# A change to a kernel

A Trainium2 kernel in raw Bass. Each change is traced through the code before it is run; then its result is given, and at the end why.

## The inputs

From the reference program:

~~~python
kernel_name = 'mk_xattn_seq_d1_seqx_r8_ac7d20'
_drawn_inputs = setup_inputs
def setup_inputs(seed: int=0):
    np.random.seed(seed)
    _w = jnp.asarray
    def _rec_inputs():
        import jax
        import jax.numpy as jnp
        _rk = jax.random.key(seed)
        x = -0.0002928 + 1 * jax.random.normal(jax.random.fold_in(_rk, 1), (16, 64, 256), jnp.float32)
        _lenS = 64 - jax.random.randint(jax.random.fold_in(_rk, 7), (16,), 0, max(1, 64 // 4) + 1, jnp.int32)
        _lenS2 = 64 - jax.random.randint(jax.random.fold_in(_rk, 8), (16,), 0, max(1, 64 // 4) + 1, jnp.int32)
        _ctx_2048P = jax.random.normal(jax.random.fold_in(_rk, 11), (16, 16, 256), jnp.float32)
        _ctx_2048c = jax.random.dirichlet(jax.random.fold_in(_rk, 511), 0.3 * jnp.ones((16,), jnp.float32), (16, 64))
        _ctx_2048t = jnp.einsum('bsk,bkd->bsd', _ctx_2048c, _ctx_2048P)
        _ctx_2048t = _ctx_2048t * jax.lax.rsqrt(jnp.mean(jnp.square(_ctx_2048t)) + 1e-12) * 0.953939
        ctx_2048 = -1.39393e-06 + 0.999914 * (_ctx_2048t + 0.3 * jax.random.normal(jax.random.fold_in(_rk, 611), (16, 64, 256), jnp.float32))
        return (x, ctx_2048)
    x, ctx_2048 = _rec_inputs()
    def _L0_xattn_setup():
        import jax, jax.numpy as jnp
        import numpy as np
        N, C, S, S2, H, CTX = (4, 64, 256, 256, 8, 64)
        EPS = 1e-05
        key = jax.random.key(seed)
        ks = jax.random.split(key, 6)
        sd = lambda fan: 1.0 / np.sqrt(fan)
        return {'input': jax.random.normal(ks[0], (N, C, S), jnp.float32), 'context': jax.random.normal(ks[1], (N, CTX, S2), jnp.float32), 'gamma': jnp.ones((C,), jnp.float32), 'beta': jnp.zeros((C,), jnp.float32), 'Wq': jax.random.normal(ks[2], (C * H, C), jnp.float32) * sd(C), 'bq': jnp.zeros((C * H,), jnp.float32), 'Wkv': jax.random.normal(ks[3], (C * H * 2, CTX), jnp.float32) * sd(CTX), 'bkv': jnp.zeros((C * H * 2,), jnp.float32), 'Wo': jax.random.normal(ks[4], (C, C * H), jnp.float32) * sd(C * H), 'bo': jnp.zeros((C,), jnp.float32)}
    _L0_xattn_all = _L0_xattn_setup()
    _L0_xattn_in = {k: v for k, v in _L0_xattn_all.items() if k in ('gamma', 'beta', 'Wq', 'bq', 'Wkv', 'bkv', 'Wo', 'bo')}
    del _L0_xattn_all
    return {'x': x, 'ctx_2048': ctx_2048, 'L0_xattn_gamma': _L0_xattn_in['gamma'], 'L0_xattn_beta': _L0_xattn_in['beta'], 'L0_xattn_Wq': _L0_xattn_in['Wq'], 'L0_xattn_bq': _L0_xattn_in['bq'], 'L0_xattn_Wkv': _L0_xattn_in['Wkv'], 'L0_xattn_bkv': _L0_xattn_in['bkv'], 'L0_xattn_Wo': _L0_xattn_in['Wo'], 'L0_xattn_bo': _L0_xattn_in['bo']}
def setup_inputs(seed=0):
    import zlib
    import numpy as np
    out = dict(_drawn_inputs(seed))
    spreads = {'L0_xattn_gamma': (1.0, 0.2),
     'L0_xattn_beta': (0.0, 0.1),
     'L0_xattn_bq': (0.0, 0.1),
     'L0_xattn_bkv': (0.0, 0.1),
     'L0_xattn_bo': (0.0, 0.1)}
    factors = {}
    for name, (base, spread) in spreads.items():
        noise = np.random.default_rng([zlib.crc32(name.encode()), seed]).standard_normal(out[name].shape)
        drawn = base * np.exp(spread * noise) if base else spread * noise
        out[name] = jnp.asarray(drawn.astype(out[name].dtype))
    for name, factor in factors.items():
        out[name] = (out[name] * factor).astype(out[name].dtype)
    return out
~~~

## The kernel

This version passes the check below. Parts that the changes do not touch are left out, as marked.

~~~python
import concourse.bass as bass
import concourse.mybir as mybir
from concourse.alu_op_type import AluOpType as ALU
from contextlib import ExitStack
N, C, S, H = 16, 64, 256, 8
P = 128
KT = S // P
PAIRS = H // 2
EPS = 1e-5
DIRECT = 2
LO_ON_VECTOR = tuple(range(N * H - 11, N * H, 2))
# ... lines 12 to 18 stand in the diff
W_BO = W_BV + H
W_GAMMA, W_BETA = W_BO + 1, W_BO + 2
W_COLS = W_BETA + 1
def xattn_program(nc, x_in, x_tiles_in, ctx_in, ctx_flat_in, wq_in, wk_in, w_in, out):
    fp32, fp32r, fp16 = mybir.dt.float32, mybir.dt.float32r, mybir.dt.float16
    ACT = mybir.ActivationFunctionType
    X = mybir.AxisListType.X
    stack = ExitStack()
    with stack:
        def sb(name, shape, dt):
            return stack.enter_context(nc.sbuf_tensor(name, shape, dt))
        def ps(name, shape):
            return stack.enter_context(nc.psum_tensor(name, shape, fp32))
        def sem(name):
            return stack.enter_context(nc.semaphore(name))
        x_raw = sb("x_raw", [C, N, S], fp32)
        ctx_raw = sb("ctx_raw", [P, N, S], fp32)
        w_sb = sb("w_sb", [P, W_COLS], fp32)
        xn = sb("xn", [C, N, S], fp32)
        x_all = sb("x_all", [P, N, S], fp32r)
        c_all = sb("c_all", [P, N, S], fp32r)
        a_hi = sb("a_hi", [P, H, 2 * C], fp32r)
        a_lo = sb("a_lo", [P, H, 2 * C], fp32r)
        b_w = sb("b_w", [P, 2, H * C], fp32r)
        bo2 = sb("bo2", [P, 1], fp32)
        x_res = sb("x_res", [P, N, P], fp32)
        x_seq = sb("x_seq", [P, 2, 2, S], fp32r)
# ... lines 46 to 49 left out
        t_a = sb("t_a", [P, 2, H, S], fp32r)
        t_b = sb("t_b", [P, 2, H, S], fp32r)
# ... lines 52 to 58 stand in the diff
        p_lo = sb("p_lo", [P, 4, KT, S], fp16)
        inv_sum = sb("inv_sum", [P, 2, 4], fp32)
        z_n = sb("z_n", [P, 2, KT, H * C], fp32)
        ctx_spread = z_n[:].rearrange("p q t k -> p (q t k)")
# ... lines 63 to 72 left out
        var = sb("var", [P, N], fp32)
        root = sb("root", [P, N], fp32)
# ... lines 75 to 81 stand in the diff
        top = sb("top", [1, 2], fp32)
        warm = sb("warm", [1, 1], fp32)
        u_bound = sb("u_bound", [1, 1], fp32)
        u_unscale = sb("u_unscale", [P, 1], fp32)
        u_scale = sb("u_scale", [P, 1], fp32)
        ps_max = ps("ps_max", [P, 2, KT * S])
        ps_sc = ps("ps_sc", [P, 2, KT * S])
        ps_z = ps("ps_z", [P, 2, 512])
        ps_t = ps("ps_t", [P, 2 * S])
# ... lines 91 to 106 stand in the diff
        dma_cmax = [sem(f"dma_cmax{b}") for b in range(2)]
        dma_cseq = [sem(f"dma_cseq{b}") for b in range(2)]
        dma_negmax = [sem(f"dma_negmax{b}") for b in range(2)]
        dma_out = [sem(f"dma_out{b}") for b in range(2)]
        pe_t, pe_s1, pe_s2, pe_av = sem("pe_t"), sem("pe_s1"), sem("pe_s2"), sem("pe_av")
        pe_u, pe_mt, pe_y = sem("pe_u"), sem("pe_mt"), sem("pe_y")
        act_thi, act_phi, act_p = sem("act_thi"), sem("act_phi"), sem("act_p")
        dve_tlo, dve_max, dve_inv, dve_zn = sem("dve_tlo"), sem("dve_max"), sem("dve_inv"), sem("dve_zn")
        dve_ulo, dve_y = sem("dve_ulo"), sem("dve_y")
        act_uhi, act_mt = sem("act_uhi"), sem("act_mt")
        pool_plo, pool_z4, dve_z2, pool_z1 = sem("pool_plo"), sem("pool_z4"), sem("dve_z2"), sem("pool_z1")
        block = stack.enter_context(nc.Block())
        def need(eng, s, count):
            if not (isinstance(count, int) and count <= 0):
                eng.wait_ge(s, count)
        def at(n, h, shift):
            dn, head = divmod(h + shift, H)
            seq = n + dn
            if isinstance(seq, int) and not 0 <= seq < N:
                return None
            return seq, dn, head
        def peeled_step(n, h, at_n, at_h):
# ... lines 129 to 138 stand in the diff
            i = m * H + head
            by_vector = sum(j <= i for j in LO_ON_VECTOR) if isinstance(i, int) else 0
            if isinstance(i, int) and i in LO_ON_VECTOR:
                eng.wait_ge(dve_plo, by_vector)
            else:
                need(eng, pool_plo, i + 1 - by_vector)
        def t_banks(turn):
# ... lines 146 to 189 stand in the diff
            def step(n, half, par, h):
                if h == 3 and (e := at(n, 0, -2 * H)):
                    m, dn, _ = e
                    need(sp, dve_y, m + 1)
                    sp.dma_start(out[:, bass.ds(m, 1), :], x_res[:, bass.ds(m, 1), :]).then_inc(dma_out[par], 16)
                if h == 1 and (e := at(n, 0, H)):
# ... lines 196 to 203 stand in the diff
                    m, dn, _ = e
# ... lines 205 to 214 stand in the diff
                if h == 6 and (e := at(n, 0, H)):
                    m, dn, _ = e
                    q = (par + dn) % 2
# ... lines 218 to 224 stand in the diff
        def _(pe):
            mm = nc.tensor.matmul
            def products_a(bank):
                for h in range(bank * H // 2, (bank + 1) * H // 2):
                    col = h % (H // 2) * 2 * C
                    last = mm(ps_max[:, bank, col:col + 2 * C].rearrange("p (d c) -> p d c", d=2), wq_bq[:, h, :],
                              wk_sb[:, h:h + 1, :].broadcast_to([C, 2, C]), start=True, stop=True)
                last.then_inc(pe_a, 1)
# ... lines 233 to 236 left out
            pe.wait_ge(dve_stats, N)
            for a in range(2):
                last = mm(ps_m[:, a * N:(a + 1) * N], mean_w[:], stats[:, :, 1 + 3 * a], start=True, stop=True)
# ... lines 240 to 259 stand in the diff
                    m, dn, first = e
                    q, bank = (par + dn) % 2, first // 2 % 2
                    if first == 0:
                        need(pe, dve_ulo, 2 * (m + 1))
                    need(pe, dve_zn, m * PAIRS + first // 2 - 1)
                    if isinstance(m, int):
                        lo_done(pe, m, first)
                    lo_done(pe, m, first + 1)
                    for head in (first, first + 1):
                        buf = head % 4
                        for qt in range(KT):
                            qs = slice(qt * P, (qt + 1) * P)
                            z0 = (qt * 2 + head % 2) * Z_W
                            for kt in range(KT):
# ... lines 274 to 276 left out
                                last = mm(ps_z[:, bank, z0:z0 + Z_W], p_lo[:, buf, kt, qs], u_h, start=False, stop=(kt == KT - 1))
                        last.then_inc(pe_av, 1)
                if h % 2 == 0 and (e := at(n, h, T_AHEAD)):
# ... lines 280 to 294 left out
                    for k in range(2):
                        mm(bank[:, k * S:(k + 1) * S], a_hi[:, head + k, :], x_seq[:, q, 0, :], start=True, stop=False)
                        last = mm(bank[:, k * S:(k + 1) * S], a_lo[:, head + k, :], x_seq[:, q, 1, :], start=False, stop=True)
                    last.then_inc(pe_t, 1)
                if e := at(n, h, 0):
# ... lines 300 to 310 left out
                    for kt in range(KT):
                        keys = slice(kt * P, (kt + 1) * P)
                        mm(ps_sc[:, bank, kt * S:(kt + 1) * S], c_seq[:, par, 0, keys], t_a[:, par, head, :], start=True, stop=False)
                        last = mm(ps_sc[:, bank, kt * S:(kt + 1) * S], c_seq[0:C + 1, par, 1, keys], t_b[0:C + 1, par, head, :],
                                  start=False, stop=True)
                    last.then_inc(pe_s2, 1)
                if e := at(n, h, MAX_AHEAD):
                    m, dn, head = e
# ... lines 319 to 325 stand in the diff
                            need(pe, dma_cmax[q], 16 * (fills(half, par, dn) - 1))
# ... lines 327 to 332 stand in the diff
                    last.then_inc(pe_s1, 1)
                if h == 1 and (e := at(n, 0, -2 * H)):
                    m, dn, _ = e
# ... lines 336 to 339 left out
                    if at(n, 0, 0):
                        need(pe, dve_ulo, 2 * (n + 1))
                    nc.tensor.transpose(ps_m[:, 0:P], z_1[:].rearrange("p t c -> p (t c)"), ident[:]).then_inc(pe_y, 1)
                if e := u_step(n, h):
# ... lines 344 to 383 stand in the diff
                def hi(to, rows):
                    nc.scalar.activation(to[:, bank * H // 2:(bank + 1) * H // 2, :].rearrange("p h c -> p (h c)"), ps_max[rows, bank, :],
                                         ACT.Copy, scale=C ** -0.5).then_inc(act_ahi, 1)
                act.wait_ge(pe_a, bank + 1)
# ... lines 388 to 417 stand in the diff
                    need(act, pe_t, m * PAIRS + head // 2 + 1)
                    need(act, pe_s2, (m - 2) * H + head + 2)
                    nc.scalar.activation(t_a[:, (par + dn) % 2, head:head + 2, :].rearrange("p h s -> p (h s)"),
                                         t_bank(m * PAIRS + head // 2), ACT.Copy).then_inc(act_thi, 1)
                if e := at(n, h, 0):
                    m, dn, head = e
                    buf = head % 4
                    scores = ps_sc[:, head % 2, :]
                    need(act, pe_s2, m * H + head + 1)
                    need(act, pe_av, m * H + head - 3)
                    nc.scalar.activation(p_hi[:, buf, :, :].rearrange("p t s -> p (t s)"), scores, ACT.Exp).then_inc(act_phi, 1)
                    lo_done(act, m, head - 2)
                    nc.scalar.activation(p_full[:, head % 2, :], scores, ACT.Exp).then_inc(act_p, 1)
                if e := u_step(n, h):
                    m, dn, kt = e
                    q = (par + dn) % 2
                    need(act, pe_u, 2 * m + kt + 1)
                    need(act, pe_av, (m - 1) * H)
                    if isinstance(m, int):
                        need(act, pool_u1, 1)
                    nc.scalar.activation(u_hi[:, q, kt, :, 0:C], ps_m[:].rearrange("p (h c) -> p h c", h=H), ACT.Copy).then_inc(act_uhi, 1)
                if h == 5 and (e := at(n, 0, H)):
                    m, dn, _ = e
                    q = (par + dn) % 2
# ... lines 442 to 450 stand in the diff
            nc.gpsimd.memset(mean_w[:], 1.0 / (2 * P)).then_inc(pool_const, 1)
            nc.gpsimd.memset(ones_row[:], 1.0).then_inc(pool_const, 1)
# ... lines 453 to 456 left out
            nc.gpsimd.memset(a_lo[C:P].bitcast(fp32), 0.0).then_inc(pool_a0, 1)
# ... lines 458 to 492 stand in the diff
                    need(pool, act_p, m * H + head + 1)
                    need(pool, pe_av, m * H + head - 3)
                    nc.gpsimd.tensor_tensor(p_lo[:, buf, :, :].rearrange("p t s -> p (t s)"), p_full[:, head % 2, :],
                                            p_hi[:, buf, :, :].rearrange("p t s -> p (t s)"), ALU.subtract).then_inc(pool_plo, 1)
                if h == 3 and (e := at(n, 0, -H)) and not last_sequence(e[0]):
                    m, dn, _ = e
                    z = z_n[:, (par + dn) % 2, :, :]
                    need(pool, dve_zn, (m + 1) * PAIRS)
                    need(pool, dve_z2, m)
                    nc.gpsimd.tensor_tensor(z_4[:], z[:, :, 0:4 * C], z[:, :, 4 * C:8 * C], ALU.add).then_inc(pool_z4, 1)
                if h == 6 and (e := at(n, 0, -H)) and not last_sequence(e[0]):
                    m, dn, _ = e
# ... lines 505 to 511 stand in the diff
            def chain(instruction):
# ... lines 513 to 528 stand in the diff
                    heads = slice(bank * H // 2, (bank + 1) * H // 2)
                    nc.vector.scalar_tensor_tensor(out=a_lo[to, heads, :].rearrange("p h c -> p (h c)"), in0=ps_max[to, bank, :],
                                                   scalar=C ** -0.5, in1=hi[:, heads, :].bitcast(fp32).rearrange("p h c -> p (h c)"),
                                                   op0=ALU.mult, op1=ALU.subtract).then_inc(dve_alo, 1)
            nc.vector.memset(x_seq[C:P, :, 1, :].bitcast(fp32), 1.0).then_inc(dve_ones, 1)
            nc.vector.memset(c_seq[C:P, :, 1, :].bitcast(fp32), 1.0).then_inc(dve_ones, 1)
            nc.vector.memset(b_w[C:P, 1, :].bitcast(fp32), 0.0).then_inc(dve_ones, 1)
            for n in range(N):
                if n % CHUNK == 0:
                    dve.wait_ge(dma_xt[n // CHUNK], 16)
                nc.vector.bn_stats(stats[:, n, :], x_res[:, n, :]).then_inc(dve_stats, 1)
            a_low(0)
            dve.wait_ge(pe_mean, 1)
            chain(nc.vector.tensor_reduce(mu[:], ps_m[:, 0:2 * N].rearrange("p (a n) -> p n a", a=2), X, ALU.add))
            mu2 = mu[:].rearrange("p (n a) -> p n a", a=1).broadcast_to([P, N, 2])
            parts = stats[:].rearrange("p n (a k) -> p n a k", a=2)
            chain(nc.vector.tensor_tensor(dev[:], parts[:, :, :, 1], mu2, ALU.subtract))
# ... lines 546 to 552 stand in the diff
            dve.wait_ge(act_root, 1)
# ... lines 554 to 587 stand in the diff
                    need(dve, act_thi, m * PAIRS + head // 2 + 1)
                    nc.vector.tensor_tensor(t_b[0:C, q, head:head + 2, :].rearrange("p h s -> p (h s)"),
                                            t_bank(m * PAIRS + head // 2)[0:C, :],
                                            t_a[0:C, q, head:head + 2, :].bitcast(fp32).rearrange("p h s -> p (h s)"),
                                            ALU.subtract).then_inc(dve_tlo, 1)
                z_step = at(n, h, -AV_BEHIND) if h % 2 == 0 else None
# ... lines 594 to 605 left out
                if e := z_step:
                    m, dn, head = e
                    need(dve, dve_inv, m * PAIRS + head // 2 + 1)
                    nc.vector.tensor_tensor(z_n[:, (par + dn) % 2, :, head // 2 * P:(head // 2 + 1) * P].rearrange("p t (k c) -> p t k c", k=2),
                                            sums[:, :, :, 0:C], inv.broadcast_to([P, KT, 2, C]), ALU.mult).then_inc(dve_zn, 1)
                if h == 5 and (e := at(n, 0, -H)):
                    m, dn, _ = e
# ... lines 613 to 618 left out
                    nc.vector.tensor_tensor(z_2[:], z_4[:, :, 0:2 * C], z_4[:, :, 2 * C:4 * C], ALU.add).then_inc(dve_z2, 1)
                    if last_sequence(m):
                        need(dve, dve_z2, m + 1)
                        need(dve, pe_y, m)
                        nc.vector.tensor_tensor(z_1[:], z_2[:, :, 0:C], z_2[:, :, C:2 * C], ALU.add).then_inc(dve_z1, 1)
                if h == 1 and (e := at(n, 0, -2 * H)):
# ... lines 625 to 632 stand in the diff
                if e := u_step(n, h):
                    m, dn, kt = e
                    q = (par + dn) % 2
                    need(dve, act_uhi, 2 * m + kt + 1)
                    nc.vector.tensor_tensor(u_lo[:, q, kt, :, :], ps_m[:].rearrange("p (h c) -> p h c", h=H), u_hi[:, q, kt, :, 0:C],
                                            ALU.subtract).then_inc(dve_ulo, 1)
                if isinstance(n, int) and n * H + h in LO_ON_VECTOR:
                    dve.wait_ge(act_p, n * H + h + 1)
# ... lines 641 to 649 stand in the diff
    import concourse.bacc as bacc
    from concourse.bass_utils import run_bass_kernel_spmd
    def heads(w):
# ... lines 653 to 655 left out
    packed = np.concatenate(
        [heads(wkv[H * C:]), heads(np.asarray(L0_xattn_Wo).T),
# ... lines 658 to 678 left out
~~~

## The check

Each version is built for the chip and then run in the instruction-level simulator with its race detector on. The run must end, and the outputs must be finite and agree with the reference within bounds. A version can fail by a data race, a semaphore race, a deadlock, NaN or inf, wrong values, a read of memory that it has not written, or a refusal by the build. The simulator fills memory that was never written with NaN and refuses most reads of bytes that still belong to an earlier tile.

## Change 1, to the kernel above

~~~diff
--- before.py
+++ after.py
@@ -12,7 +12,8 @@
 T_EARLY = 6
 T_AHEAD, MAX_AHEAD, AV_BEHIND = 14, 12, 3
 CHUNK = 4
-PIECES = ((0, 1), (1, 2)) + tuple((n, n + 2) for n in range(2, N, 2))
+C_PIECES = ((0, 2), (2, 4), (4, 8), (8, 12), (12, 16))
+X_LOADS = ((0, 2), (2, 4), (4, 16))
 U_TOP = 16384.0
 U_W = C + 2
 W_V, W_O, W_BV = 0, H * C, 2 * H * C
@@ -52,7 +53,7 @@
         neg_max = sb("neg_max", [P, 2, H, KT], fp32)
         neg_max_rows = sb("neg_max_rows", [H * KT, 2, P], fp32r)
         p_full = sb("p_full", [P, 2, KT * S], fp32)
-        b_sb = p_full[:, 0, :]
+        b_sb = sb("b_sb", [P, H * C], fp32)[:]
         wk_sb = p_full[0:C, 1, :].rearrange("p (h c) -> p h c", h=H)
         p_hi = sb("p_hi", [P, 4, KT, S], fp16)
         wq_bq = p_hi[0:C].rearrange("p b t s -> p (b t s)").bitcast(fp32).rearrange("p (h c) -> p h c", h=H)
@@ -75,7 +76,6 @@
         y0 = sb("y0", [P, N], fp32)
         y1 = sb("y1", [P, N], fp32)
         y2 = sb("y2", [P, N], fp32)
-        rstd = sb("rstd", [P, N], fp32)
         xn_scale = sb("xn_scale", [P, N], fp32)
         xn_shift = sb("xn_shift", [P, N], fp32)
         tops = sb("tops", [P, 2], fp32)
@@ -91,16 +91,17 @@
         ps_m = ps("ps_m", [P, 512])
         Z_W = C + 1
         dma_xt = [sem(f"dma_xt{c}") for c in range(N // CHUNK)]
-        dma_x = [sem(f"dma_x{g}") for g in range(2)]
-        dma_qk, dma_w, dma_flat = sem("dma_qk"), sem("dma_w"), sem("dma_flat")
-        dma_c = [sem(f"dma_c{c}") for c in range(N // CHUNK)]
+        dma_x = [sem(f"dma_x{g}") for g in range(len(X_LOADS))]
+        dma_qk, dma_w, dma_w_tail, dma_flat = sem("dma_qk"), sem("dma_w"), sem("dma_w_tail"), sem("dma_flat")
+        dma_c = [sem(f"dma_c{c}") for c in range(len(C_PIECES))]
         pool_const, pool_a0, pool_u1 = sem("pool_const"), sem("pool_a0"), sem("pool_u1")
         dve_plo, dve_z1 = sem("dve_plo"), sem("dve_z1")
         pool_xn, dve_ones = sem("pool_xn"), sem("dve_ones")
-        pool_c_hi, pool_c_lo, pool_xb = sem("pool_c_hi"), sem("pool_c_lo"), sem("pool_xb")
+        act_chi, dve_clo, pool_clo, pool_xb = sem("act_chi"), sem("dve_clo"), sem("pool_clo"), sem("pool_xb")
+        dve_tops = sem("dve_tops")
         dve_step = sem("dve_step")
-        dve_stats, dve_q, dve_var, dve_xn, dve_xlo = sem("dve_stats"), sem("dve_q"), sem("dve_var"), sem("dve_xn"), sem("dve_xlo")
-        dve_tops, dve_bound, dve_scale, dve_bo, dve_uscale, pool_b, dve_alo = sem("dve_tops"), sem("dve_bound"), sem("dve_scale"), sem("dve_bo"), sem("dve_uscale"), sem("pool_b"), sem("dve_alo")
+        dve_stats, dve_q, dve_var, dve_xlo = sem("dve_stats"), sem("dve_q"), sem("dve_var"), sem("dve_xlo")
+        dve_bound, dve_scale, dve_bo, dve_uscale, act_bhi, dve_blo, dve_alo = sem("dve_bound"), sem("dve_scale"), sem("dve_bo"), sem("dve_uscale"), sem("act_bhi"), sem("dve_blo"), sem("dve_alo")
         act_table, act_root, act_ahi, act_xhi, act_b = sem("act_table"), sem("act_root"), sem("act_ahi"), sem("act_xhi"), sem("act_b")
         pe_mean, pe_var, pe_a, pe_bw, pe_tops, pe_bound = sem("pe_mean"), sem("pe_var"), sem("pe_a"), sem("pe_bw"), sem("pe_tops"), sem("pe_bound")
         dma_xseq = [sem(f"dma_xseq{b}") for b in range(2)]
@@ -129,10 +130,12 @@
             return isinstance(n, int) and (n, h) == (at_n, at_h)
         def direct(m):
             return isinstance(m, int) and m < DIRECT
-        def chunks_by(n, m):
-            return N // CHUNK if n == FIRST - 1 else m // CHUNK + 1
-        def pieces_by(n, m):
-            return len(PIECES) if n == FIRST - 1 else next(p for p, (_, end) in enumerate(PIECES) if m < end) + 1
+        def c_ready(eng, m):
+            piece = next(p for p, (_, end) in enumerate(C_PIECES) if m < end)
+            if piece:
+                eng.wait_ge(pool_clo, piece)
+            else:
+                eng.wait_ge(dve_clo, 1)
         def last_sequence(m):
             return isinstance(m, int) and m == N - 1
         def lo_done(eng, m, head):
@@ -146,44 +149,48 @@
             return 3 if isinstance(turn, int) and turn < T_EARLY else 1
         def t_bank(turn):
             return (ps_t[:], ps_z[:, 0], ps_z[:, 1])[turn % 3 if t_banks(turn) == 3 else 0]
-        X_HIGH_AT = {(-2, 7): 2, (-1, 1): 3, (-1, 3): 4, (-1, 6): 5, (-1, 7): 6, (0, 1): 7, (0, 3): 8}
-        X_LOW_AT = {(-1, 2): 2, (-1, 7): 3, (0, 1): 4, (0, 3): 5, (0, 5): 6, (1, 1): 7, (1, 3): 8}
-        FIRST, LAST = 2, 11
-        def run(eng, step):
-            for n in range(-3, FIRST):
-                for h in range(H):
-                    step(n, n // 2, n % 2, h)
-            with eng.Fori(FIRST // 2, (LAST + 1) // 2) as pair:
-                for par in range(2):
-                    for h in range(H):
-                        step(pair * 2 + par, pair, par, h)
-            for n in range(LAST + 1, N + 2):
+        X_HIGH_AT = {(-2, 3): 2, (-2, 5): 3, (-1, 2): 4, (-1, 4): 5} | {(m - 5, 2): m for m in range(6, N)}
+        X_LOW_AT = {(-1, 1): 2, (-1, 3): 3} | {(m - 4, 3): m for m in range(4, N)}
+        XN_AT = {(m - 5, 4): m for m in range(6, N)}
+        C_HIGH_AT = {(-2, 4): 1, (-1, 1): 2, (-1, 3): 3, (0, 3): 4}
+        XB_AT = {(c * CHUNK + 1, 6): c for c in range(N // CHUNK)}
+        C_LOW_AT = {(2, 0): 4}
+        def run(step):
+            for n in range(-3, N + 2):
                 for h in range(H):
                     step(n, n // 2, n % 2, h)
         def u_step(n, h):
-            if isinstance(n, int) and (n, h) in ((-1, 7), (0, 1)):
-                return 0, -n, n + 1
-            if h in (3, 7) and not (isinstance(n, int) and n < 0) and (e := at(n, 0, H)):
+            if n == 0:
+                return {2: (0, 0, 0), 3: (0, 0, 1), 6: (1, 1, 0), 7: (1, 1, 1)}.get(h)
+            if h in (3, 7) and n > 0 and (e := at(n, 0, H)):
                 return e[0], 1, h // 4
             return None
         def fills(half, par, dn):
             return half + (par + dn) // 2 + 1
         def chunk(c):
             return slice(c * CHUNK, (c + 1) * CHUNK)
+        def load_x(eng, g):
+            first, end = X_LOADS[g]
+            eng.dma_start(x_raw[:, first:end, :], x_in[:, first:end, :]).then_inc(dma_x[g], 16)
         def load_ctx(eng, c):
+            first, end = C_PIECES[c]
             for part in range(2):
-                eng.dma_start(ctx_raw[part * C:(part + 1) * C, chunk(c)], ctx_in[:, chunk(c), :]).then_inc(dma_c[c], 16)
+                eng.dma_start(ctx_raw[part * C:(part + 1) * C, first:end], ctx_in[:, first:end, :]).then_inc(dma_c[c], 16)
         @block.sync
         def _(sp):
+            sp.dma_start(wk_sb, wk_in).then_inc(dma_qk, 16)
             for c in range(N // CHUNK):
                 sp.dma_start(x_res[:, chunk(c), :], x_tiles_in[:, chunk(c), :]).then_inc(dma_xt[c], 16)
-            sp.dma_start(x_raw[:, chunk(0), :], x_in[:, chunk(0), :]).then_inc(dma_x[0], 16)
+            load_x(sp, 0)
             load_ctx(sp, 0)
+            load_x(sp, 1)
+            sp.dma_start(w_sb[0:C, 0:W_BO], w_in[:, 0:W_BO]).then_inc(dma_w, 16)
+            load_ctx(sp, 1)
             sp.dma_start(ctx_spread, ctx_flat_in).then_inc(dma_flat, 16)
-            load_ctx(sp, 1)
-            sp.dma_start(x_raw[:, CHUNK:N, :], x_in[:, CHUNK:N, :]).then_inc(dma_x[1], 16)
-            for c in range(2, N // CHUNK):
-                load_ctx(sp, c)
+            load_ctx(sp, 2)
+            load_x(sp, 2)
+            load_ctx(sp, 3)
+            load_ctx(sp, 4)
             x_from, x_to, c_from = x_all[:].bitcast(fp32), x_seq[:].bitcast(fp32), c_all[:].bitcast(fp32)
             c_to, c_max_to, rows_from = c_seq[:].bitcast(fp32), c_max[:].bitcast(fp32), neg_max_rows[:].bitcast(fp32)
             t_b_to = t_b[:].bitcast(fp32)
@@ -196,8 +203,7 @@
                     m, dn, _ = e
                     q = (par + dn) % 2
                     need(sp, pe_s2, (n - 1) * H + H)
-                    if isinstance(n, int):
-                        need(sp, pool_c_lo, chunks_by(n, m))
+                    c_ready(sp, m)
                     for slot, rows in ((0, P), (1, C)):
                         sp.dma_start(c_to[0:rows, q, slot:slot + 1, :], c_from[0:rows, bass.ds(m, 1), :]).then_inc(dma_cseq[q], 16)
                 if h == 5 and (e := at(n, 0, 3 * H)) and not direct(e[0]):
@@ -205,10 +211,9 @@
                     q = (par + dn) % 2
                     need(sp, pe_t, (n + 1) * PAIRS + PAIRS)
                     need(sp, pe_s1, (n + 1) * H + H)
-                    if isinstance(n, int):
-                        need(sp, act_xhi, pieces_by(n, m))
-                        need(sp, dve_xlo, pieces_by(n, m))
-                        need(sp, pool_c_lo, chunks_by(n, m))
+                    need(sp, act_xhi, m + 1)
+                    need(sp, dve_xlo, m + 1)
+                    c_ready(sp, m)
                     for slot, rows in ((0, P), (1, C)):
                         sp.dma_start(x_to[0:rows, q, slot:slot + 1, :], x_from[0:rows, bass.ds(m, 1), :]).then_inc(dma_xseq[q], 16)
                     sp.dma_start(c_max_to[:, q:q + 1, :], c_from[:, bass.ds(m, 1), :]).then_inc(dma_cmax[q], 16)
@@ -218,7 +223,7 @@
                     need(sp, act_mt, m + 1)
                     sp.dma_start(t_b_to[C:C + 1, q, :, :].rearrange("o h (t s) -> o (h t) s", t=KT),
                                  rows_from[:, q, :]).then_inc(dma_negmax[q], 16)
-            run(sp, step)
+            run(step)
             for b in range(2):
                 sp.wait_ge(dma_out[b], 16 * (N // 2))
         @block.tensor
@@ -240,20 +245,27 @@
             last.then_inc(pe_mean, 1)
             pe.wait_ge(dve_q, 1)
             mm(ps_m[:, 64:64 + 2 * N], mean_w[:], dev2[:].rearrange("p n a -> p (n a)"), start=True, stop=True).then_inc(pe_var, 1)
-            pe.wait_ge(dma_w, 16 * 2)
-            for h in range(H):
-                wo_h = w_sb[0:C, W_O + h * C:W_O + (h + 1) * C]
-                for half in range(2):
-                    rows = slice(half * C, (half + 1) * C)
-                    mm(ps_sc[rows, 0, h * C:(h + 1) * C], w_sb[0:C, W_V + h * C:W_V + (h + 1) * C], wo_h, start=True, stop=True)
-                    last = mm(ps_sc[rows, 1, 0:1], wo_h, w_sb[0:C, W_BV + h:W_BV + h + 1], start=(h == 0), stop=(h == H - 1))
-            last.then_inc(pe_bw, 1)
+            def products_b(heads):
+                for h in heads:
+                    wv_h, wo_h = (w_sb[0:C, w + h * C:w + (h + 1) * C] for w in (W_V, W_O))
+                    for half in range(2):
+                        rows = slice(half * C, (half + 1) * C)
+                        mm(ps_sc[rows, 0, h * C:(h + 1) * C], wv_h, wo_h, start=True, stop=True)
+                        last = mm(ps_sc[rows, 1, 0:1], wo_h, w_sb[0:C, W_BV + h:W_BV + h + 1], start=(h == 0), stop=(h == H - 1))
+                last.then_inc(pe_bw, 1)
             def step(n, half, par, h):
-                if peeled_step(n, h, -2, 7):
+                if peeled_step(n, h, -2, 4):
+                    pe.wait_ge(dma_w, 16)
+                    pe.wait_ge(dma_w_tail, 32)
+                    products_b(range(0, H // 2))
+                if peeled_step(n, h, -2, 5):
+                    products_b(range(H // 2, H))
+                if peeled_step(n, h, -1, 6):
                     pe.wait_ge(dve_tops, 2)
+                    pe.wait_ge(act_mt, 1)
                     nc.tensor.transpose(ps_m[0:1, 0:P], tops[:, 0:1], ident[:])
                     nc.tensor.transpose(ps_m[0:1, P:2 * P], tops[:, 1:2], ident[:]).then_inc(pe_tops, 1)
-                if peeled_step(n, h, -1, 2):
+                if peeled_step(n, h, -1, 7):
                     pe.wait_ge(dve_bound, 1)
                     mm(ps_m[:, S:S + 1], ones_row[:], u_bound[:], start=True, stop=True).then_inc(pe_bound, 1)
                 if h % 2 == 0 and (e := at(n, h, -AV_BEHIND - 1)):
@@ -319,7 +331,7 @@
                     q, bank = (par + dn) % 2, head % 2
                     if direct(m):
                         c_m = c_all[:, m, :]
-                        need(pe, pool_c_lo, 1)
+                        c_ready(pe, m)
                     else:
                         c_m = c_max[:, q, :]
                         if head == 0:
@@ -327,6 +339,9 @@
                     if head % 2 == 0:
                         need(pe, act_thi, m * PAIRS + head // 2 + 1)
                     need(pe, dve_max, m * H + head - 1)
+                    if m == 0 and head < 2:
+                        pe.wait_ge(dve_alo, 2 * (head + 1))
+                        pe.wait_ge(act_ahi, 3 * (head + 1))
                     for qt in range(KT):
                         last = mm(ps_max[:, bank, qt * S:(qt + 1) * S], t_a[:, q, head, qt * P:(qt + 1) * P], c_m,
                                   start=True, stop=True)
@@ -344,40 +359,41 @@
                     m, dn, kt = e
                     q = (par + dn) % 2
                     keys = slice(kt * P, (kt + 1) * P)
-                    if isinstance(m, int) and m == 0:
+                    if kt == 0:
+                        need(pe, dma_cseq[q], 32 * fills(half, par, dn))
+                    if m == 0:
                         if kt == 0:
-                            need(pe, dma_cseq[q], 32)
-                            need(pe, pool_b, 3)
-                            need(pe, dve_ones, 3)
-                            need(pe, act_mt, 1)
+                            pe.wait_ge(act_bhi, 1)
+                            pe.wait_ge(dve_blo, 1)
+                            pe.wait_ge(dve_ones, 3)
                         else:
-                            need(pe, dve_ulo, 1)
+                            pe.wait_ge(dve_ulo, 1)
+                    elif m == 1:
+                        if kt == 0:
+                            pe.wait_ge(act_mt, 2)
+                        else:
+                            pe.wait_ge(dve_ulo, 3)
                     elif kt == 0:
-                        need(pe, dma_cseq[q], 32 * fills(half, par, dn))
-                        if isinstance(n, int) and n < 2:
-                            need(pe, dve_ulo, 2 * m)
+                        if m == 2:
+                            pe.wait_ge(dve_ulo, 4)
                         else:
-                            need(pe, dve_y, n - 1)
+                            pe.wait_ge(dve_y, m - 2)
                     else:
-                        need(pe, act_mt, n + 2)
+                        pe.wait_ge(act_mt, m + 1)
                     mm(ps_m[:], c_seq[:, q, 0, keys], b_w[:, 0, :], start=True, stop=False)
                     mm(ps_m[:], c_seq[:, q, 1, keys], b_w[:, 1, :], start=False, stop=True).then_inc(pe_u, 1)
                 if h == 5 and (e := at(n, 0, H)):
                     m, dn, _ = e
                     need(pe, dve_max, (m + 1) * H)
-                    if isinstance(m, int) and m == 0:
-                        need(pe, dve_uscale, 1)
-                    else:
-                        need(pe, dve_ulo, 2 * m + 1)
+                    need(pe, dve_ulo, 2 * m if m < 2 else 2 * m + 1)
                     nc.tensor.transpose(ps_m[0:H * KT, 0:P], neg_max[:, (par + dn) % 2, :, :].rearrange("p h t -> p (h t)"),
                                         ident[:]).then_inc(pe_mt, 1)
-            run(pe, step)
+            run(step)
         @block.scalar
         def _(act):
             act.dma_start(wq_bq, wq_in).then_inc(dma_qk, 16)
-            act.dma_start(wk_sb, wk_in).then_inc(dma_qk, 16)
-            act.dma_start(w_sb[0:C, :], w_in).then_inc(dma_w, 16)
-            act.dma_start(w_sb[C:P, W_BO:W_COLS], w_in[:, W_BO:W_COLS]).then_inc(dma_w, 16)
+            for part in range(2):
+                act.dma_start(w_sb[part * C:(part + 1) * C, W_BO:W_COLS], w_in[:, W_BO:W_COLS]).then_inc(dma_w_tail, 16)
             act.wait_ge(pool_const, 3)
             nc.scalar.activation(warm[:], ones_row[:, 0:1], ACT.Sqrt).then_inc(act_table, 1)
             def a_high(bank):
@@ -388,30 +404,26 @@
                 hi(a_hi[0:C], slice(0, C))
                 hi(a_lo[C:C + 1], slice(C, C + 1))
                 hi(a_hi[C:P], slice(0, C))
-            def x_high(p):
-                first, end = PIECES[p]
-                piece = xn[:, first:end, :]
-                if first < DIRECT:
-                    act.wait_ge(dve_xn, end)
-                else:
-                    act.wait_ge(pool_xn, end - DIRECT)
-                if first < DIRECT:
-                    for slot in range(2):
-                        last = nc.scalar.activation(x_seq[0:C, first:end, slot, :], piece, ACT.Copy)
-                else:
-                    last = nc.scalar.activation(x_all[0:C, first:end, :], piece, ACT.Copy)
+            def x_high(m):
+                act.wait_ge(dma_x[next(g for g, (_, end) in enumerate(X_LOADS) if m < end)], 16)
+                for to in (x_seq[0:C, m, 0, :], x_seq[0:C, m, 1, :]) if m < DIRECT else (x_all[0:C, m, :],):
+                    last = nc.scalar.activation(to, x_raw[:, m, :], ACT.Identity, bias=xn_shift[0:C, m:m + 1], scale=xn_scale[0:C, m:m + 1])
                 last.then_inc(act_xhi, 1)
+            def c_high(c):
+                first, end = C_PIECES[c]
+                act.wait_ge(dma_c[c], 32)
+                nc.scalar.activation(c_all[:, first:end, :], ctx_raw[:, first:end, :], ACT.Copy).then_inc(act_chi, 1)
             act.wait_ge(pool_a0, 1)
             a_high(0)
             a_high(1)
+            c_high(0)
             act.wait_ge(dve_var, 1)
             nc.scalar.activation(root[:], var[:], ACT.Sqrt).then_inc(act_root, 1)
             act.wait_ge(act_table, 1)
             nc.scalar.activation(warm[:], ones_row[:, 0:1], ACT.Exp).then_inc(act_table, 1)
+            act.wait_ge(dve_scale, 1)
             x_high(0)
             x_high(1)
-            act.wait_ge(pe_bw, 1)
-            nc.scalar.activation(b_sb, ps_sc[:, 0, :], ACT.Copy).then_inc(act_b, 1)
             def step(n, half, par, h):
                 if h % 2 == 0 and (e := at(n, h, T_AHEAD)):
                     m, dn, head = e
@@ -442,9 +454,17 @@
                     need(act, pe_mt, m + 1)
                     need(act, dma_negmax[q], 16 * (fills(half, par, dn) - 1))
                     nc.scalar.activation(neg_max_rows[:, q, :], ps_m[0:H * KT, 0:P], ACT.Copy).then_inc(act_mt, 1)
-                if (p := X_HIGH_AT.get((n, h)) if isinstance(n, int) else None):
-                    x_high(p)
-            run(act, step)
+                if (m := X_HIGH_AT.get((n, h))):
+                    x_high(m)
+                if (c := C_HIGH_AT.get((n, h))):
+                    c_high(c)
+                if peeled_step(n, h, -2, 7):
+                    act.wait_ge(pe_bw, 2)
+                    nc.scalar.activation(b_sb, ps_sc[:, 0, :], ACT.Copy).then_inc(act_b, 1)
+                if peeled_step(n, h, 0, 0):
+                    act.wait_ge(dve_uscale, 1)
+                    nc.scalar.activation(b_w[:, 0, :], b_sb, ACT.Copy, scale=u_scale[:]).then_inc(act_bhi, 1)
+            run(step)
         @block.gpsimd
         def _(pool):
             nc.gpsimd.memset(ident[:], 0.0).then_inc(pool_const, 1)
@@ -458,35 +478,36 @@
             pool.wait_ge(pool_a0, 1)
             nc.gpsimd.memset(u_hi[:, :, :, :, C:U_W], 1.0).then_inc(pool_u1, 1)
             pool.wait_ge(pool_u1, 1)
-            def split_ctx(c):
-                pool.wait_ge(dma_c[c], 32)
-                nc.gpsimd.tensor_scalar(c_all[:, chunk(c), :], ctx_raw[:, chunk(c), :], 1.0, 1.0, ALU.mult, ALU.mult).then_inc(pool_c_hi, 1)
-                pool.wait_ge(pool_c_hi, c + 1)
-                nc.gpsimd.tensor_tensor(c_all[C:P, chunk(c), :], ctx_raw[C:P, chunk(c), :], c_all[C:P, chunk(c), :].bitcast(fp32),
-                                        ALU.subtract).then_inc(pool_c_lo, 1)
-                pool.wait_ge(pool_c_lo, c + 1)
-            split_ctx(0)
-            split_ctx(1)
-            for c, seqs in ((0, range(DIRECT, CHUNK)), (1, range(CHUNK, N))):
-                pool.wait_ge(dma_x[c], 16)
-                pool.wait_ge(dve_scale, 1)
-                for n in seqs:
-                    nc.gpsimd.tensor_scalar(xn[:, n, :], x_raw[:, n, :], xn_scale[0:C, n:n + 1], xn_shift[0:C, n:n + 1],
-                                            ALU.mult, ALU.add).then_inc(pool_xn, 1)
-            pool.wait_ge(pool_xn, N - DIRECT)
-            split_ctx(2)
-            pool.wait_ge(dve_uscale, 1)
-            nc.gpsimd.tensor_scalar(b_sb, b_sb, 1.0, u_scale[:], ALU.mult, ALU.mult).then_inc(pool_b, 1)
-            pool.wait_ge(pool_b, 1)
-            nc.gpsimd.tensor_scalar(b_w[:, 0, :], b_sb, 1.0, 1.0, ALU.mult, ALU.mult).then_inc(pool_b, 1)
-            pool.wait_ge(pool_b, 2)
-            nc.gpsimd.tensor_tensor(b_w[0:C, 1, :], b_sb[0:C], b_w[0:C, 0, :].bitcast(fp32), ALU.subtract).then_inc(pool_b, 1)
-            pool.wait_ge(pool_b, 3)
-            split_ctx(3)
+            xn_done = [0]
+            def normalise(m):
+                xn_done[0] = m + 1
+                pool.wait_ge(dma_x[next(g for g, (_, end) in enumerate(X_LOADS) if m < end)], 16)
+                nc.gpsimd.tensor_scalar(xn[:, m, :], x_raw[:, m, :], xn_scale[0:C, m:m + 1], xn_shift[0:C, m:m + 1],
+                                        ALU.mult, ALU.add).then_inc(pool_xn, 1)
+            def c_low(c):
+                first, end = C_PIECES[c]
+                pool.wait_ge(act_chi, c + 1)
+                pool.wait_ge(pool_xn, xn_done[0])
+                nc.gpsimd.tensor_tensor(c_all[C:P, first:end, :], ctx_raw[C:P, first:end, :], c_all[C:P, first:end, :].bitcast(fp32),
+                                        ALU.subtract).then_inc(pool_clo, 1)
+                pool.wait_ge(pool_clo, c)
+            pool.wait_ge(dve_scale, 1)
+            for m in range(4):
+                normalise(m)
+            c_low(1)
+            c_low(2)
+            normalise(4)
+            normalise(5)
+            c_low(3)
             def step(n, half, par, h):
-                if peeled_step(n, h, 1, 6):
+                if (m := XN_AT.get((n, h))):
+                    normalise(m)
+                if (c := C_LOW_AT.get((n, h))):
+                    pool.wait_ge(pool_plo, n * H + h)
+                    c_low(c)
+                if (c := XB_AT.get((n, h))) is not None:
                     pool.wait_ge(dve_bo, 1)
-                    nc.gpsimd.tensor_scalar(x_res[:], x_res[:], 1.0, bo2[:], ALU.mult, ALU.add).then_inc(pool_xb, 1)
+                    nc.gpsimd.tensor_scalar(x_res[:, chunk(c), :], x_res[:, chunk(c), :], 1.0, bo2[:], ALU.mult, ALU.add).then_inc(pool_xb, 1)
                 if (e := at(n, h, 0)) and not (isinstance(e[0], int) and e[0] * H + e[2] in LO_ON_VECTOR):
                     m, dn, head = e
                     buf = head % 4
@@ -505,7 +526,7 @@
                     need(pool, dve_z2, m + 1)
                     need(pool, pe_y, m)
                     nc.gpsimd.tensor_tensor(z_1[:], z_2[:, :, 0:C], z_2[:, :, C:2 * C], ALU.add).then_inc(pool_z1, 1)
-            run(pool, step)
+            run(step)
         @block.vector
         def _(dve):
             steps = [0]
@@ -513,16 +534,11 @@
                 steps[0] += 1
                 instruction.then_inc(dve_step, 1)
                 dve.wait_ge(dve_step, steps[0])
-            def normalise(p):
-                first, end = PIECES[p]
-                for n in range(first, end):
-                    nc.vector.tensor_scalar(xn[:, n, :], x_raw[:, n, :], xn_scale[0:C, n:n + 1], xn_shift[0:C, n:n + 1],
-                                            ALU.mult, ALU.add).then_inc(dve_xn, 1)
-            def x_low(p):
-                first, end = PIECES[p]
-                dve.wait_ge(act_xhi, p + 1)
-                to = x_seq[:, first:end, 0, :] if first < DIRECT else x_all[:, first:end, :]
-                nc.vector.tensor_tensor(to[C:P], xn[:, first:end, :], to[0:C].bitcast(fp32), ALU.subtract).then_inc(dve_xlo, 1)
+            def x_low(m):
+                dve.wait_ge(act_xhi, m + 1)
+                dve.wait_ge(pool_xn, m + 1)
+                to = x_seq[:, m, 0, :] if m < DIRECT else x_all[:, m, :]
+                nc.vector.tensor_tensor(to[C:P], xn[:, m, :], to[0:C].bitcast(fp32), ALU.subtract).then_inc(dve_xlo, 1)
             def a_low(bank):
                 dve.wait_ge(act_ahi, 3 * (bank + 1))
                 for to, hi in ((slice(0, C), a_hi[0:C]), (slice(C + 32, C + 33), a_lo[C:C + 1])):
@@ -546,7 +562,10 @@
             chain(nc.vector.tensor_tensor(dev2[:], dev[:], dev[:], ALU.mult))
             nc.vector.scalar_tensor_tensor(out=dev2[:], in0=parts[:, :, :, 2], scalar=2.0 / P, in1=dev2[:], op0=ALU.mult,
                                            op1=ALU.add).then_inc(dve_q, 1)
-            a_low(1)
+            dve.wait_ge(act_chi, 1)
+            first, end = C_PIECES[0]
+            nc.vector.tensor_tensor(c_all[C:P, first:end, :], ctx_raw[C:P, first:end, :], c_all[C:P, first:end, :].bitcast(fp32),
+                                    ALU.subtract).then_inc(dve_clo, 1)
             dve.wait_ge(pe_var, 1)
             chain(nc.vector.tensor_reduce(var[:], ps_m[:, 64:64 + 2 * N].rearrange("p (n a) -> p n a", a=2), X, ALU.add))
             nc.vector.tensor_scalar_add(var[:], var[:], EPS).then_inc(dve_var, 1)
@@ -554,34 +573,33 @@
             chain(nc.vector.reciprocal(y0[:], root[:]))
             chain(nc.vector.tensor_tensor(y1[:], y0[:], y0[:], ALU.mult))
             chain(nc.vector.tensor_tensor(y1[:], y1[:], var[:], ALU.mult))
-            chain(nc.vector.tensor_scalar(y2[:], y1[:], -0.5, 1.5, ALU.mult, ALU.add))
-            chain(nc.vector.tensor_tensor(rstd[:], y0[:], y2[:], ALU.mult))
-            dve.wait_ge(dma_w, 16 * 2)
-            chain(nc.vector.tensor_scalar(xn_scale[0:C], rstd[0:C], w_sb[0:C, W_GAMMA:W_GAMMA + 1], None, ALU.mult))
+            chain(nc.vector.scalar_tensor_tensor(out=y2[:], in0=y1[:], scalar=-3.0, in1=y0[:], op0=ALU.add, op1=ALU.mult))
+            dve.wait_ge(dma_w_tail, 32)
+            chain(nc.vector.tensor_scalar(xn_scale[0:C], y2[0:C], w_sb[0:C, W_GAMMA:W_GAMMA + 1], -0.5, ALU.mult, ALU.mult))
             chain(nc.vector.tensor_tensor(xn_shift[0:C], mu[0:C], xn_scale[0:C], ALU.mult))
             nc.vector.tensor_scalar(xn_shift[0:C], xn_shift[0:C], -1.0, w_sb[0:C, W_BETA:W_BETA + 1], ALU.mult, ALU.add).then_inc(dve_scale, 1)
-            dve.wait_ge(dve_scale, 1)
-            dve.wait_ge(dma_x[0], 16)
-            normalise(0)
-            normalise(1)
             x_low(0)
+            a_low(1)
             x_low(1)
-            dve.wait_ge(dma_flat, 16)
-            nc.vector.tensor_reduce(tops[:, 0:1], ctx_spread, X, ALU.max, apply_absolute_value=True).then_inc(dve_tops, 1)
-            dve.wait_ge(pe_bw, 1)
-            nc.vector.tensor_tensor(bo2[:], ps_sc[:, 1, 0:1], w_sb[:, W_BO:W_BO + 1], ALU.add).then_inc(dve_bo, 1)
             def step(n, half, par, h):
-                if peeled_step(n, h, -2, 5):
+                if peeled_step(n, h, -1, 4):
+                    dve.wait_ge(dma_flat, 16)
+                    nc.vector.tensor_reduce(tops[:, 0:1], ctx_spread, X, ALU.max, apply_absolute_value=True).then_inc(dve_tops, 1)
                     dve.wait_ge(act_b, 1)
                     nc.vector.tensor_reduce(tops[:, 1:2], b_sb, X, ALU.max, apply_absolute_value=True).then_inc(dve_tops, 1)
-                if peeled_step(n, h, -1, 0):
+                    nc.vector.tensor_tensor(bo2[:], ps_sc[:, 1, 0:1], w_sb[:, W_BO:W_BO + 1], ALU.add).then_inc(dve_bo, 1)
+                if peeled_step(n, h, -1, 6):
                     dve.wait_ge(pe_tops, 1)
                     chain(nc.vector.tensor_reduce(top[:], ps_m[0:1, 0:2 * P].rearrange("p (a q) -> p a q", a=2), X, ALU.max))
                     nc.vector.tensor_tensor(u_bound[:], top[:, 0:1], top[:, 1:2], ALU.mult).then_inc(dve_bound, 1)
-                if peeled_step(n, h, -1, 3):
+                if peeled_step(n, h, -1, 7):
                     dve.wait_ge(pe_bound, 1)
                     chain(nc.vector.tensor_scalar(u_unscale[:], ps_m[:, S:S + 1], C / U_TOP, 1e-30, ALU.mult, ALU.max))
                     nc.vector.reciprocal(u_scale[:], u_unscale[:]).then_inc(dve_uscale, 1)
+                if peeled_step(n, h, 0, 1):
+                    dve.wait_ge(act_bhi, 1)
+                    nc.vector.scalar_tensor_tensor(out=b_w[0:C, 1, :], in0=b_sb[0:C], scalar=u_scale[0:C], in1=b_w[0:C, 0, :].bitcast(fp32),
+                                                   op0=ALU.mult, op1=ALU.subtract).then_inc(dve_blo, 1)
                 if h % 2 == 0 and (e := at(n, h, T_AHEAD)):
                     m, dn, head = e
                     q = (par + dn) % 2
@@ -625,8 +643,7 @@
                     m, dn, _ = e
                     q = (par + dn) % 2
                     need(dve, pe_y, m + 1)
-                    if isinstance(m, int):
-                        need(dve, pool_xb, 1)
+                    need(dve, pool_xb, m // CHUNK + 1)
                     nc.vector.scalar_tensor_tensor(out=x_res[:, bass.ds(m, 1), :], in0=ps_m[:, 0:P].rearrange("p (o s) -> p o s", o=1),
                                                    scalar=u_unscale[:], in1=x_res[:, bass.ds(m, 1), :], op0=ALU.mult,
                                                    op1=ALU.add).then_inc(dve_y, 1)
@@ -641,9 +658,9 @@
                     dve.wait_ge(pe_av, n * H + h - 3)
                     nc.vector.tensor_tensor(p_lo[:, h % 4, :, :].rearrange("p t s -> p (t s)"), p_full[:, h % 2, :],
                                             p_hi[:, h % 4, :, :].rearrange("p t s -> p (t s)"), ALU.subtract).then_inc(dve_plo, 1)
-                if (p := X_LOW_AT.get((n, h)) if isinstance(n, int) else None):
-                    x_low(p)
-            run(dve, step)
+                if (m := X_LOW_AT.get((n, h))):
+                    x_low(m)
+            run(step)
 def kernel(x, ctx_2048, L0_xattn_gamma, L0_xattn_beta, L0_xattn_Wq, L0_xattn_bq, L0_xattn_Wkv, L0_xattn_bkv, L0_xattn_Wo,
            L0_xattn_bo):
     import numpy as np
~~~

### Trace

1. The diff in its order.
- `C_PIECES`, `X_LOADS` replace `PIECES`. `b_sb` gets its own 2 KiB buffer (it was `p_full[:, 0]`), and `rstd` (64 bytes) goes.
- Semaphores: `dma_x` ×3, `dma_c` ×5, `dma_w_tail`, `act_chi`, `dve_clo`, `pool_clo`, `act_bhi`, `dve_blo` come in.
- `c_ready` replaces `chunks_by`. The schedule tables are rewritten, and `run` unrolls n = -3..17 in place of `Fori`.
- SP: load order; waits before the `c_seq` and `x_seq` DMAs.
- PE: `products_b` moves to steps (-2,4) and (-2,5); tops to (-1,6), bound to (-1,7); S1 gains waits; the `u_step` and `pe_mt` waits on `ps_m` change.
- ACT: `x_high` normalises from `x_raw`; `c_high`; `b_sb` copy at (-2,7); `b_w` high at (0,0).
- Pool: `normalise`, `c_low`, per-chunk `x_res` bias.
- DVE: first context low part, shorter rstd, `a_low(1)` later, tops, bound, `b_w` low.

2. Does the new rstd agree? `y1 = y0²·var`; `y2 = (y1 - 3)·y0`; `xn_scale = y2·gamma·(-0.5)`, which is `y0(1.5 - 0.5·y1)·gamma`. The same. Each step is in `chain`, and gamma has `dve.wait_ge(dma_w_tail, 32)`. The last, `xn_shift`, carries `dve_scale`, on which ACT and Pool wait.

3. Weight bytes. `W_BO` = 1024 + 8 = 1032, so the SP load brings V, O and the value bias for rows 0:64, and the two tail loads bring columns 1032:1035 for all 128 rows. `products_b` reads only the former and waits on both semaphores. `wk_sb` and `wq_bq` now come from two queues on `dma_qk`; two completions still make 32. The `PE` wait on it is in lines left out and the total is unchanged.

4. `x` pieces. `x_high(m)` waits on the load group of m: 0,1 group 0; 2,3 group 1; 4..15 group 2. Its order is 0,1 in the prologue, then (-2,3) 2, (-2,5) 3, (-1,2) 4, (-1,4) 5, (1,2) 6, up to (10,2) 15, so `act_xhi` reads m+1. `normalise` runs 0..3, 4, 5, then (1,4) 6 to (10,4) 15: `pool_xn` m+1. `x_low`: (-1,1) 2, (-1,3) 3, (0,3) 4, (2,3) 6, (11,3) 15, with waits on both. SP for m = 2 at (-1,5) wants 3 and 3; m = 15 at (12,5) wants 16. Every producer is at an earlier step. The high half from ACT's fused multiply-add can differ in the last bits from Pool's two roundings, but the low half is `xn - hi`, which absorbs it.

5. Context pieces. `c_high(0)` gives `act_chi` 1; DVE subtracts and sets `dve_clo`. Pieces 1..4 are at ACT (-2,4), (-1,1), (-1,3), (0,3); Pool's `c_low(c)` waits `act_chi` c+1, leaving `pool_clo` 1..4. `c_ready` for m = 2 wants 1, m = 4 wants 2, m = 15 wants 4. `c_low(4)` at (2,0) first waits `pool_plo` 16, all heads of sequences 0 and 1, which Pool already issued; none of them is in `LO_ON_VECTOR` (117 and up).

6. Can Pool's prologue deadlock, since `c_low(3)` needs ACT at (-1,3)? ACT up to there waits on loads, `pe_t`, `pe_bw` and `dve_scale`. PE and DVE there need `pool_xn` up to 4, issued before `c_low(1)`. Pool's `p_lo` work starts at (0,0). No edge returns to the blocked part.

7. `a_low(1)` now follows `x_low(0)`, so may PE use `a_lo` heads 4..7 too early? T turns fall at (-2,2) heads 0,1, (-2,4) heads 2,3, (-2,6) heads 4,5. S1 of m = 0 head 1 is at (-2,5) with `pe.wait_ge(dve_alo, 4)` and `act_ahi` 6, ahead of (-2,6) on PE's queue. The same waits protect `ps_max`: head 0 overwrites bank 0 after `dve_alo` 2 and `act_ahi` 3, head 1 bank 1 after 4 and 6. For heads 0..3, `a_low(0)` still precedes `x_low(0)` on DVE.

8. `ps_sc`. `products_b` splits an accumulation in bank 1 column 0 over two steps; `start` is at h = 0 only, and no other `ps_sc` write lies between, as scores begin at (0,0). ACT copies bank 0 after `pe_bw` 2; DVE reads bank 1 after `act_b`. PE reaches (0,0) only past `dve_bound` at (-1,7), issued by DVE after `bo2`; the Trainium skill states VectorE's queue is strict FIFO. Closed without the lines left out at 300-310.

9. `ps_m` in order. `pe_mt` m = 0 at (-1,5) waits `dve_max` 8, past the variance reads. Tops at (-1,6) waits `act_mt` 1. Bound waits `dve_bound`. u of m = 0 at (0,2) waits `act_bhi`, which waits `dve_uscale`, so column 256 has been read; kt = 1 at (0,3) waits `dve_ulo` 1. `pe_mt` m = 1 at (0,5) waits 2. u of m = 1 at (0,6) waits `act_mt` 2, at (0,7) `dve_ulo` 3. m = 2 at (1,3) waits 4; `pe_mt` waits 5; (1,7) waits `act_mt` 3. The y transpose at (2,1) waits `dve_ulo` 6, and m = 3 at (2,3) waits `dve_y` 1. m = 15 at (14,3) waits `dve_y` 13, set at (14,1). Every tenant is released by its last reader, because `dve_ulo` follows `act_uhi`.

10. Does u arrive in time without a cycle? AV of m = 0 starts at (0,4) and waits `dve_ulo` 2, set by (0,3). PE at (0,2) needs `dve_blo` from DVE (0,1), which needs ACT (0,0), which needs only the score of head 0. The tops chain alternates PE (-1,6), DVE (-1,6), PE (-1,7), DVE (-1,7), each wait standing before later work. `c_seq[0]` is refilled at (1,1) after `pe_s2` 8, past both u matmuls of m = 0; for m = 1, at (2,1) after `pe_s2` 16.

11. `b_w`. ACT writes slot 0 from `b_sb` scaled by the `[P,1]` `u_scale`; DVE writes rows 0:64 of slot 1 with operands all starting at partition 0; rows 64:128 are zero from the memset, waited as `dve_ones` 3. `b_sb` no longer shares with the `p_full` that ACT writes at (0,0), so later reading is safe.

12. Residual bias: Pool at (1,6), (5,6), (9,6), (13,6) after `dve_bo`; DVE wants `m // CHUNK + 1` at (2,1), (6,1), (10,1), (14,1). Ordered.

13. Weighing. No fault appears in the printed lines. The riskiest new access is the read of `a_lo` heads 4,5 at (-2,6), closed by `pe.wait_ge(dve_alo, 2 * (head + 1))` at (-2,5); next is `ps_m`, closed in step 9. What remains is lines left out that might use a removed name or old count. The forecast is a pass.

Verdict before the run: it passes the check (chance of passing: 88 in 100).

### Result

The version passed the check. It also gave the right result on a Trainium2 chip.

## Why change 1 passed

A near version failed with a data race:

~~~text
RaceCondition: Serialization hazard (Pool instruction with Q7 core 4 reading SBUF partitions 64-79 then Pool instruction with Q7 core 0 reading SBUF partitions 64-79): the earlier instruction is Pool instruction #40 and engine Pool is only synchronized with Pool instructions through #36 when the current instruction issues; two Q7 cores both reading, or both writing, the same 16 SBUF partitions at the same time can corrupt data and hang the Pool engine (seen on trn2 hardware). Make the Pool engine wait for the earlier instruction's completion before it issues the current one.
Earlier instruction:
[cut]
~~~

From that version to this one:

~~~diff
--- before.py
+++ after.py
@@ -504,4 +504,5 @@
                     normalise(m)
                 if (c := C_LOW_AT.get((n, h))):
+                    pool.wait_ge(pool_plo, n * H + h)
                     c_low(c)
                 if (c := XB_AT.get((n, h))) is not None:
~~~

The easiest place to break was Pool's late `c_low(4)` at step (2,0). It works on `c_all[C:P]` and `ctx_raw[C:P]`, which start at partition 64, so core 0 reads partitions 64-79. The neighbouring `p_lo` subtraction starts at partition 0, so core 4 reads those same partitions. Two cores must not read them together; that rule comes from the message, and the skill's GPSIMD page adds that consecutive Pool instructions are no barrier between cores.

`pool.wait_ge(pool_plo, n * H + h)` waits for 16, and those increments end with the `p_lo` of (1,7), the last Pool instruction before `c_low(4)`. Without it the remaining waits are `act_chi` 5 and `pool_xn` 7, and the latter reaches back only to `normalise(6)` at (1,4).

The near version lacks just that line. Its message has Pool synchronized through #36 while #40 is open. #40 is likely the `p_lo` of (1,7) and #36 that of (1,5), which ACT's `lo_done(act, m, head - 2)` proves done; between them come the `x_res` bias, the `p_lo` of (1,6) and `z_1`.

The next Pool instruction is held by `pool.wait_ge(pool_clo, c)`.

The trace in hindsight. The forecast was right, but the place that the near version breaks was not tested. Step 5 quotes the `pool_plo` 16 wait and asks only whether it can be met; it never says that `c_low` starts at partition 64 and `p_lo` at 0, and step 13 names `a_lo` as riskiest instead.

Step 10 is false at "which needs only the score of head 0": ACT at (0,0) also has `act.wait_ge(dve_uscale, 1)` and, for m = 1 head 6, `pe_t` 8. Both are produced earlier, so no cycle follows.

Step 6's list of what ACT waits on is too short. ACT's prologue also waits for `pool_const` 3, `pool_a0` 1, `pe_a`, `dve_var` 1 and `act_table` 1. Pool issues the first two before `c_low(1)`, so the conclusion of no deadlock holds.

Step 3 leans on the `dma_qk` wait in left-out lines. The pass settles the doubts about left-out names and counts.

To carry over. When a change moves a Pool instruction on operands starting at partition 64 among Pool instructions starting at 0, check that Pool waits for completion of the one just before it, and that the next waits for it, even where no data is shared.
